# Top-two routed low-rank experts and a sign-matrix feed-forward with residual

A Trainium2 kernel in raw Bass, and a series of changes to it. Each change is traced through the code, then its result is given.

The kernel forms `m_full` from `W`, `sign` and a softplus scale plus an identity, then multiplies each tile of `x` by one wide matrix that holds router, low-rank and folded columns. Every fp32 operand of a `matmul` call is split into a high and a low FP32R part, and the tensor engine sums three products per chunk in a ring of four pairs of PSUM banks. The vector engine transposes inputs and computes the top-two gate, the scalar engine makes high parts and copies results out, gpsimd makes low parts, and the sync queue stores most of the results. Counting semaphores order all of it: each tile adds one to `xt_lo_made`, `ht_lo_made`, `y_summed` and `y_copied`. The last two tiles are computed by `finish`, which also borrows three free PSUM banks as `p_ht` for transposes of `h_gated`.

## The inputs

The reference program's inputs, by name, type and shape:

~~~text
x: float32 [128, 32, 512]
itok_B_0_7: int32 [128]
L0_cond_W: float32 [512, 512]
L0_cond_Wr: float32 [8, 512]
L0_cond_A: float32 [8, 16, 512]
L0_cond_B: float32 [8, 512, 16]
L0_ffn_sign: float32 [512, 512]
L0_ffn_scale: float32 []
~~~

## The kernel

This version passes the check below.

~~~python
import concourse.bass as bass
from concourse import mybir
from contextlib import ExitStack
FP32 = mybir.dt.float32
BF16 = mybir.dt.bfloat16
FP32R = mybir.dt.float32r
INT32 = mybir.dt.int32
UINT32 = mybir.dt.uint32
ALU = mybir.AluOpType
ACT = mybir.ActivationFunctionType
P = 128
Q = 32
LANG_BIAS = 5.0
SCALING = 32.0 / 16.0
def adaln_ffn_kernel(nc: bass.Bass, x, lang_ids, W, Wr, A, B, sign, scale, out):
    BATCH, TILES, D = x.shape
    O = W.shape[0]
    E, R = A.shape[0], A.shape[1]
    ER = E * R
    NQ = P // Q
    KC = D // P
    OC = O // P
    HEAD = E + ER
    WIDE = HEAD + D
    Y0 = D // 2
    BANKS = ((0, 0, HEAD + Y0), (1, HEAD + Y0, WIDE))
    assert BATCH == P and ER == P and D % (NQ * Q) == 0 and HEAD + Y0 <= 512 and O == KC * P
    WARM_UPS = 19
    HALF = D // 2
    EARLY = 1
    RING = 4
    x_load = x.rearrange("(g b) t (i c) -> i b t g c", b=Q, i=NQ)
    w_load = W.rearrange("(j p) d -> p j d", p=P)
    sign_load = sign.rearrange("(j p) n -> p j n", p=P)
    a_load = A.rearrange("e r d -> (e r) d").rearrange("(g b) (i c) -> i b g c", b=Q, i=NQ)
    wr_load = Wr.rearrange("e (i c) -> i e c", i=NQ)
    b_load = B.rearrange("e (j p) r -> j p e r", p=P)
    ctx = ExitStack()
    with ctx:
        def sb(name, shape, dt=FP32):
            return ctx.enter_context(nc.sbuf_tensor(name, shape, dt))
        def sem(name):
            return ctx.enter_context(nc.semaphore(name))
        w_in = sb("w_in", [P, OC, D])
        sign_in = sb("sign_in", [P, OC, D])
        a_in = sb("a_in", [P, NQ, P])
        wr_in = sb("wr_in", [P, P])
        at = sb("at", [P, NQ, KC, Q])
        wrt = sb("wrt", [P, KC, Q])
        b_in = sb("b_in", [P, OC, E, R])
        id_rows = sb("id_rows", [P, Q], INT32)
        ids_in = sb("ids_in", [P, Q], INT32)
        scale_rows = sb("scale_rows", [P, 1])
        scale_spread = sb("scale_spread", [P, Q])
        scale_in = sb("scale_in", [P, Q])
        w_hi = sb("w_hi", [P, OC, KC, NQ, Q], FP32R)
        w_lo = sb("w_lo", [P, OC, KC, NQ, Q], FP32R)
        sign_hi = sb("sign_hi", [P, OC, D], FP32R)
        sign_lo = sb("sign_lo", [P, OC, D], FP32R)
        b_hi = sb("b_hi", [P, OC, E, R], FP32R)
        b_lo = sb("b_lo", [P, OC, E, R], FP32R)
        wide_hi = sb("wide_hi", [P, KC, WIDE], FP32R)
        wide_lo = sb("wide_lo", [P, KC, WIDE], FP32R)
        m_full = sb("m_full", [P, KC, D])
        b2_hi = sb("b2_hi", [P, D], FP32R)
        b2_lo = sb("b2_lo", [P, D], FP32R)
        ident = sb("ident", [P, P])
        eye = sb("eye", [P, KC, D])
        expert_no_int = sb("expert_no_int", [P, E], INT32)
        expert_no = sb("expert_no", [P, E])
        lang = sb("lang", [P, 1])
        bias = sb("bias", [P, E])
        sp = sb("sp", [P, 12])
        exp_neg = sb("exp_neg", [P, 1])
        ln_one = sb("ln_one", [P, 1])
        x_in = [sb(f"x_in{n}", [P, NQ, P]) for n in range(RING)]
        xt = [sb(f"xt{n}", [P, NQ, KC, Q]) for n in range(RING)]
        xt_hi = [sb(f"xt_hi{n}", [P, KC, P], FP32R) for n in range(RING)]
        xt_lo = [sb(f"xt_lo{n}", [P, KC, P], FP32R) for n in range(RING)]
        logits = sb("logits", [P, E])
        top = sb("top", [P, 8])
        top_at = sb("top_at", [P, 8], UINT32)
        top_no = sb("top_no", [P, 2])
        e2 = sb("e2", [P, 1])
        denom = sb("denom", [P, 1])
        rdenom = sb("rdenom", [P, 1])
        second = sb("second", [P, E])
        gate = sb("gate", [P, E])
        h_gated = [sb(f"h_gated{n}", [P, ER]) for n in range(RING)]
        h_moved = [sb(f"h_moved{n}", [P, NQ, Q]) for n in range(RING)]
        ht = sb("ht", [ER, NQ, Q])
        ht_hi = sb("ht_hi", [ER, P], FP32R)
        ht_lo = sb("ht_lo", [ER, P], FP32R)
        y = [sb(f"y{n}", [P, D]) for n in range(RING)]
        pair = [[ctx.enter_context(nc.psum_tensor(f"pair{n}{k}", [P, 512], FP32)) for k in range(2)]
                for n in range(RING)]
        p_b2 = pair[3][0]
        p_m = [pair[1][0], pair[1][1], pair[2][0], pair[2][1]]
        p_ht = {TILES - 3: pair[(TILES - 1) % RING][1], TILES - 2: pair[(TILES - 4) % RING][0],
                TILES - 1: pair[(TILES - 4) % RING][1]}
        a_loaded = sem("a_loaded")
        wr_loaded = sem("wr_loaded")
        w_loaded = [sem(f"w_loaded{j}") for j in range(OC)]
        sign_loaded = [sem(f"sign_loaded{j}") for j in range(OC)]
        b_loaded = sem("b_loaded")
        scale_loaded = sem("scale_loaded")
        ids_loaded = sem("ids_loaded")
        zeroed = sem("zeroed")
        ident_made = sem("ident_made")
        eye_made = sem("eye_made")
        experts_numbered = sem("experts_numbered")
        vec_done = sem("vec_done")
        rows_zeroed = sem("rows_zeroed")
        ids_turned = sem("ids_turned")
        ids_cast = sem("ids_cast")
        bias_made = sem("bias_made")
        exp_neg_made = sem("exp_neg_made")
        neg_abs_made = sem("neg_abs_made")
        ln_one_made = sem("ln_one_made")
        softplus_made = sem("softplus_made")
        wr_zeroed = sem("wr_zeroed")
        head_turned = sem("head_turned")
        head_hi_made = sem("head_hi_made")
        head_lo_made = sem("head_lo_made")
        first_half_made = sem("first_half_made")
        first_sign_made = sem("first_sign_made")
        w_hi_made = sem("w_hi_made")
        early_sign_hi_made = sem("early_sign_hi_made")
        sign_hi_made = sem("sign_hi_made")
        w_lo_made = sem("w_lo_made")
        sign_lo_made = sem("sign_lo_made")
        b_hi_made = sem("b_hi_made")
        b_lo_made = sem("b_lo_made")
        m_summed = sem("m_summed")
        m_full_made = sem("m_full_made")
        m_hi_made = sem("m_hi_made")
        m_lo_made = sem("m_lo_made")
        m_lo_second_made = sem("m_lo_second_made")
        b2_summed = sem("b2_summed")
        b2_hi_made = sem("b2_hi_made")
        b2_lo_made = sem("b2_lo_made")
        x_loaded = [sem(f"x_loaded{n}") for n in range(RING)]
        y_stored = [sem(f"y_stored{n}") for n in range(RING)]
        xt_made = sem("xt_made")
        xt_hi_made = sem("xt_hi_made")
        xt_lo_made = sem("xt_lo_made")
        head_ready = sem("head_ready")
        wide_done = sem("wide_done")
        logits_made = sem("logits_made")
        top_made = sem("top_made")
        top_at_made = sem("top_at_made")
        top_no_made = sem("top_no_made")
        e2_made = sem("e2_made")
        denom_made = sem("denom_made")
        rdenom_made = sem("rdenom_made")
        second_made = sem("second_made")
        gate_made = sem("gate_made")
        h_gated_made = sem("h_gated_made")
        h_arrived = [sem(f"h_arrived{n}") for n in range(RING)]
        ht_made = sem("ht_made")
        ht_turned = sem("ht_turned")
        ht_hi_made = sem("ht_hi_made")
        ht_lo_made = sem("ht_lo_made")
        y_summed = sem("y_summed")
        y_copied = sem("y_copied")
        y_first_copied = sem("y_first_copied")
        last_summed = sem("last_summed")
        last_copied = sem("last_copied")
        last_stored = sem("last_stored")
        block = ctx.enter_context(nc.Block())
        def slot(r, d=0):
            return (r + d) % RING
        def turn(q, r, d=0):
            return q + (r + d) // RING
        LEAD = 2
        LAG = 3
        LATE = TILES - 3
        FIRST = LAG + RING
        LOOPS = (TILES - LEAD - RING - FIRST) // RING
        AFTER = FIRST + RING * LOOPS
        def steps(eng, step, end=TILES + LAG):
            for s in range(FIRST):
                step(s // RING, s % RING, s)
            with eng.Fori(1, 1 + LOOPS) as q:
                for r in range(FIRST - RING, FIRST):
                    step(q, r, None)
            for s in range(AFTER, end):
                step(s // RING, s % RING, s)
        def has(s, d):
            return s is None or 0 <= s + d < TILES
        @block.sync
        def _(sp_eng):
            def load(q, r, t):
                for i in range(NQ):
                    sp_eng.dma_start(x_in[r % RING][Q * i:Q * i + Q, :, :], x_load[i, :, t, :, :])\
                        .then_inc(x_loaded[r % RING], 16)
            def store(q, r, d):
                sp_eng.wait_ge(y_copied, RING * q + r + d + 1)
                sp_eng.dma_start(out[:, RING * q + r + d, :], y[slot(r, d)][:, :])\
                    .then_inc(y_stored[slot(r, d)], 16)
            def store_last():
                n = (TILES - 1) % RING
                sp_eng.wait_ge(last_copied, 1)
                sp_eng.dma_start(out[:, TILES - 1, 0:Y0], y[n][:, 0:Y0]).then_inc(last_stored, 16)
            for j in range(OC):
                sp_eng.dma_start(w_in[:, j, :], w_load[:, j, :]).then_inc(w_loaded[j], 16)
                if j == 1:
                    sp_eng.wait_ge(rows_zeroed, 2)
                    sp_eng.dma_start(scale_rows[0:P:Q, :], scale.partition_broadcast(NQ)).then_inc(scale_loaded, 16)
            sp_eng.dma_start(sign_in[:, OC - 1, :], sign_load[:, OC - 1, :]).then_inc(sign_loaded[OC - 1], 16)
            load(0, 0, 0)
            for i in range(NQ):
                sp_eng.dma_start(a_in[Q * i:Q * i + Q, :, :], a_load[i, :, :, :]).then_inc(a_loaded, 16)
            for j in range(OC):
                sp_eng.dma_start(b_in[:, j, :, :], b_load[j, :, :, :]).then_inc(b_loaded, 16)
            for t in range(1, RING):
                load(0, t, t)
            for t in range(RING, RING + 2):
                sp_eng.wait_ge(xt_made, t - RING + 1)
                load(1, t - RING, t)
            def move_h(q, r, d):
                n = slot(r, d)
                sp_eng.wait_ge(h_gated_made, RING * q + r + d + 1)
                for i in range(NQ):
                    sp_eng.dma_start(h_moved[n][Q * i:Q * i + Q, :, :], h_gated[n][:, Q * i:Q * i + Q])\
                        .then_inc(h_arrived[n], 16)
            def turnover(q, r, s):
                if s is None or 0 <= s - LEAD - 1 < LATE:
                    move_h(q, r, -LEAD - 1)
                if s is None or s >= LAG + LEAD:
                    store(q, r, -LAG - LEAD)
            for s in range(LAG + LEAD):
                turnover(s // RING, s % RING, s)
            loops = (LATE - LAG) // RING
            with sp_eng.Fori(1, 1 + loops) as q:
                for r in range(LAG + LEAD - RING, LAG + LEAD):
                    turnover(q, r, None)
            for s in range(LAG + LEAD + RING * loops, TILES + LAG + LEAD - 1):
                turnover(s // RING, s % RING, s)
            store_last()
            sp_eng.wait_ge(last_stored, 16)
            for n in range(RING):
                sp_eng.wait_ge(y_stored[n], 16 * len(range(n, TILES, RING)))
        @block.gpsimd
        def _(pool):
            nc.gpsimd.iota(expert_no_int[:, :], [[1, E]], base=0, channel_multiplier=0)\
                .then_inc(experts_numbered, 1)
            pool.wait_ge(zeroed, 2)
            nc.gpsimd.affine_select(out=ident[:, :], in_=ident[:, :], compare_op=ALU.not_equal, fill=1.0,
                                    base=0, pattern=[[-1, P]], channel_multiplier=1).then_inc(ident_made, 1)
            for j in range(KC):
                part = eye[:, j, :].rearrange("p (i k a) -> p i k a", i=NQ, k=KC)[:, :, j, :]
                nc.gpsimd.affine_select(out=part, in_=part, compare_op=ALU.not_equal, fill=1.0, base=0,
                                        pattern=[[-Q, NQ], [-1, Q]], channel_multiplier=1)\
                    .then_inc(eye_made, 1)
            for j in range(OC):
                if j < EARLY:
                    pool.wait_ge(early_sign_hi_made, j + 1)
                else:
                    pool.wait_ge(sign_hi_made, j - EARLY + 1)
                nc.gpsimd.tensor_tensor(sign_lo[:, j, :], sign_in[:, j, :], sign_hi[:, j, :].bitcast(FP32),
                                        ALU.subtract).then_inc(sign_lo_made, 1)
            def low_x(q, r, d):
                pool.wait_ge(xt_hi_made, RING * q + r + d + 1)
                n = slot(r, d)
                nc.gpsimd.tensor_tensor(xt_lo[n][:, :, :].rearrange("p j (g b) -> p g j b", g=NQ),
                                        xt[n][:, :, :, :],
                                        xt_hi[n][:, :, :].bitcast(FP32).rearrange("p j (g b) -> p g j b", g=NQ),
                                        ALU.subtract).then_inc(xt_lo_made, 1)
            low_x(0, 0, 0)
            pool.wait_ge(ids_turned, 1)
            pool.wait_ge(experts_numbered, 1)
            nc.gpsimd.tensor_copy(expert_no[:, :], expert_no_int[:, :]).then_inc(ids_cast, 1)
            nc.gpsimd.tensor_copy(lang[:, :], ids_in[:, 0:1]).then_inc(ids_cast, 1)
            pool.wait_ge(ids_cast, 2)
            nc.gpsimd.tensor_scalar(bias[:, :], expert_no[:, :], lang[:, 0:1], LANG_BIAS,
                                    ALU.is_equal, ALU.mult).then_inc(bias_made, 1)
            pool.wait_ge(m_hi_made, 2)
            nc.gpsimd.tensor_tensor(wide_lo[:, 1, HEAD:WIDE], m_full[:, 1, :],
                                    wide_hi[:, 1, HEAD:WIDE].bitcast(FP32), ALU.subtract)\
                .then_inc(m_lo_second_made, 1)
            low_x(0, 1, 0)
            def step(q, r, s):
                if has(s, LEAD):
                    low_x(q, r, LEAD)
            steps(pool, step)
        @block.scalar
        def _(act):
            for j in range(OC - 1):
                act.dma_start(sign_in[:, j, :], sign_load[:, j, :]).then_inc(sign_loaded[j], 16)
            nc.scalar.preload_act_table_set("natural_log_exp_and_others")
            for j in range(OC):
                act.wait_ge(w_loaded[j], 16)
                w_parts = w_in[:, j, :].rearrange("p (i k a) -> p k i a", i=NQ, k=KC)
                if j == 0:
                    nc.scalar.activation(w_hi[:, 0, 0:2, :, :], w_parts[:, 0:2, :, :], ACT.Copy)\
                        .then_inc(first_half_made, 1)
                    nc.scalar.activation(w_hi[:, 0, 2:KC, :, :], w_parts[:, 2:KC, :, :], ACT.Copy)\
                        .then_inc(w_hi_made, 1)
                else:
                    nc.scalar.activation(w_hi[:, j, :, :, :], w_parts, ACT.Copy).then_inc(w_hi_made, 1)
                if j >= EARLY:
                    act.wait_ge(sign_loaded[j], 16)
                    nc.scalar.activation(sign_hi[:, j, :], sign_in[:, j, :], ACT.Copy).then_inc(sign_hi_made, 1)
                if j == 2:
                    act.wait_ge(neg_abs_made, 1)
                    nc.scalar.activation(exp_neg[:, :], sp[:, 0:1], ACT.Exp).then_inc(exp_neg_made, 1)
                    act.wait_ge(exp_neg_made, 1)
                    nc.scalar.activation(ln_one[:, :], exp_neg[:, :], ACT.Ln, bias=1.0).then_inc(ln_one_made, 1)
            def high_x(q, r, d, first=False):
                n = slot(r, d)
                act.wait_ge(xt_made, RING * q + r + d + 1)
                if not first:
                    act.wait_ge(wide_done, RING * q + r + d + 1 - RING)
                nc.scalar.activation(xt_hi[n][:, :, :].rearrange("p j (g b) -> p g j b", g=NQ),
                                     xt[n][:, :, :, :], ACT.Copy).then_inc(xt_hi_made, 1)
            act.wait_ge(wr_zeroed, 1)
            act.wait_ge(rows_zeroed, 1)
            for i in range(NQ):
                act.dma_start(wr_in[Q * i:Q * i + E, :], wr_load[i, :, :]).then_inc(wr_loaded, 16)
            act.dma_start(id_rows[0:P:Q, :], lang_ids.rearrange("(g b) -> g b", g=NQ)).then_inc(ids_loaded, 16)
            high_x(0, 0, 0, first=True)
            act.wait_ge(b_loaded, 16 * OC)
            nc.scalar.activation(b_hi[:, :, :, :], b_in[:, :, :, :],
                                 ACT.Copy).then_inc(b_hi_made, 1)
            act.wait_ge(head_turned, 1)
            nc.scalar.activation(wide_hi[:, :, E:HEAD].rearrange("p j (g b) -> p g j b", g=NQ), at[:, :, :, :],
                                 ACT.Copy).then_inc(head_hi_made, 1)
            act.wait_ge(head_turned, 2)
            nc.scalar.activation(wide_hi[:, :, 0:E], wrt[:, :, 0:E], ACT.Copy).then_inc(head_hi_made, 1)
            for k in range(KC):
                act.wait_ge(m_full_made, k + 1)
                nc.scalar.activation(wide_hi[:, k, HEAD:WIDE], m_full[:, k, :], ACT.Copy).then_inc(m_hi_made, 1)
            def load(q, r, d):
                n = slot(r, d)
                act.wait_ge(xt_made, RING * q + r + d + 1 - RING)
                for i in range(NQ):
                    act.dma_start(x_in[n][Q * i:Q * i + Q, :, :], x_load[i, :, RING * q + r + d, :, :])\
                        .then_inc(x_loaded[n], 16)
            high_x(0, 1, 0, first=True)
            act.wait_ge(softplus_made, 1)
            act.wait_ge(b2_summed, 1)
            nc.scalar.activation(b2_hi[:, :], p_b2[:, :], ACT.Copy, scale=sp[:, 11:12]).then_inc(b2_hi_made, 1)
            def high_h(done, late):
                if late is None:
                    act.wait_ge(ht_made, done - LAG + 1)
                    nc.scalar.activation(ht_hi[:, :].rearrange("p (b g) -> p g b", g=NQ), ht[:, :, :], ACT.Copy)\
                        .then_inc(ht_hi_made, 1)
                else:
                    act.wait_ge(ht_turned, late - LATE + 1)
                    act.wait_ge(y_summed, late)
                    nc.scalar.activation(ht_hi[:, :], p_ht[late][:, 0:P], ACT.Copy).then_inc(ht_hi_made, 1)
            def step(q, r, s):
                if s is None or 0 <= s - LAG < LATE:
                    high_h(RING * q + r, None)
                if has(s, -1):
                    act.wait_ge(top_made, RING * q + r)
                    nc.scalar.activation(e2[:, :], top[:, 0:1], ACT.Exp, bias=top[:, 1:2], scale=-1.0)\
                        .then_inc(e2_made, 1)
                if s != 0 and has(s, 1 + RING):
                    load(q, r, 1 + RING)
                if s in (TILES - 1, TILES, TILES + 1):
                    high_h(s, s - 2)
                if has(s, -LAG):
                    n = slot(r, -LAG)
                    act.wait_ge(y_summed, RING * q + r - LAG + 1)
                    if s is None or s - LAG >= RING:
                        act.wait_ge(y_stored[n], 16 * turn(q, r, -LAG))
                    if s != TILES - 1 + LAG:
                        nc.scalar.activation(y[n][:, 0:Y0], pair[n][0][:, HEAD:HEAD + Y0], ACT.Copy)\
                            .then_inc(y_first_copied, 1)
                    nc.scalar.activation(y[n][:, Y0:D], pair[n][1][:, 0:D - Y0], ACT.Copy).then_inc(y_copied, 1)
                if has(s, LEAD):
                    high_x(q, r, LEAD, first=(s is not None and s + LEAD < RING))
            steps(act, step)
            act.wait_ge(y_copied, TILES)
            act.dma_start(out[:, TILES - 1, Y0:D], y[(TILES - 1) % RING][:, Y0:D])\
                .then_inc(y_stored[(TILES - 1) % RING], 16)
        @block.vector
        def _(dve):
            chain = [0]
            def link(ins):
                chain[0] += 1
                ins.then_inc(vec_done, 1)
                dve.wait_ge(vec_done, chain[0])
            nc.vector.memset(id_rows[:, :], 0).then_inc(rows_zeroed, 1)
            nc.vector.memset(scale_rows[:, :], 0.0).then_inc(rows_zeroed, 1)
            nc.vector.memset(scale_spread[:, :], 0.0).then_inc(rows_zeroed, 1)
            nc.vector.memset(ident[:, :], 0.0).then_inc(zeroed, 1)
            nc.vector.memset(wr_in[:, :], 0.0).then_inc(wr_zeroed, 1)
            nc.vector.memset(eye[:, :, :], 0.0).then_inc(zeroed, 1)
            def low_w(j):
                dve.wait_ge(w_hi_made, j + 1)
                nc.vector.tensor_tensor(w_lo[:, j, :, :, :],
                                        w_in[:, j, :].rearrange("p (i k a) -> p k i a", i=NQ, k=KC),
                                        w_hi[:, j, :, :, :].bitcast(FP32), ALU.subtract).then_inc(w_lo_made, 1)
            def turn_x(q, r, d, first=False):
                n = slot(r, d)
                dve.wait_ge(x_loaded[n], 16 * NQ * (turn(q, r, d) + 1))
                if not first:
                    dve.wait_ge(xt_lo_made, RING * q + r + d + 1 - RING)
                nc.vector.transpose(xt[n][:, :, :, :].rearrange("p g j b -> p (g j b)"),
                                    x_in[n][:, :, :].rearrange("p g c -> p (g c)")).then_inc(xt_made, 1)
            for j in range(EARLY):
                dve.wait_ge(sign_loaded[j], 16)
                nc.vector.tensor_copy(sign_hi[:, j, 0:HALF], sign_in[:, j, 0:HALF]).then_inc(first_sign_made, 1)
                nc.vector.tensor_copy(sign_hi[:, j, HALF:D], sign_in[:, j, HALF:D]).then_inc(early_sign_hi_made, 1)
                low_w(j)
            low_w(1)
            dve.wait_ge(scale_loaded, 16)
            dve.wait_ge(rows_zeroed, 3)
            link(nc.vector.tensor_scalar(scale_spread[:, :], scale_spread[:, :], scale_rows[:, 0:1], None, ALU.add))
            link(nc.vector.transpose(scale_in[:, :], scale_spread[:, :]))
            nc.vector.tensor_scalar(sp[:, 0:1], scale_in[:, 0:1], -1.0, scale_in[:, 0:1], ALU.mult, ALU.min)\
                .then_inc(neg_abs_made, 1)
            low_w(2)
            dve.wait_ge(exp_neg_made, 1)
            link(nc.vector.tensor_scalar(sp[:, 1:2], exp_neg[:, :], 1.0, None, ALU.add))
            link(nc.vector.tensor_scalar(sp[:, 2:3], sp[:, 1:2], -1.0, None, ALU.add))
            link(nc.vector.tensor_scalar(sp[:, 3:4], sp[:, 2:3], 0.0, sp[:, 2:3], ALU.is_equal, ALU.add))
            link(nc.vector.reciprocal(sp[:, 4:5], sp[:, 3:4]))
            dve.wait_ge(ln_one_made, 1)
            link(nc.vector.tensor_scalar(sp[:, 5:6], sp[:, 2:3], 0.0, ln_one[:, 0:1], ALU.is_equal, ALU.add))
            link(nc.vector.tensor_scalar(sp[:, 6:7], sp[:, 5:6], sp[:, 4:5], exp_neg[:, 0:1], ALU.mult, ALU.mult))
            link(nc.vector.tensor_scalar(sp[:, 10:11], scale_in[:, 0:1], 0.0, sp[:, 6:7], ALU.max, ALU.add))
            nc.vector.tensor_scalar(sp[:, 11:12], sp[:, 10:11], SCALING, None, ALU.mult).then_inc(softplus_made, 1)
            softplus = sp[:, 10:11]
            low_w(3)
            turn_x(0, 0, 0, first=True)
            dve.wait_ge(a_loaded, 16 * NQ)
            nc.vector.transpose(at[:, :, :, :].rearrange("p g j b -> p (g j b)"),
                                a_in[:, :, :].rearrange("p g c -> p (g c)")).then_inc(head_turned, 1)
            dve.wait_ge(wr_loaded, 16 * NQ)
            nc.vector.transpose(wrt[:, :, :].rearrange("p j b -> p (j b)"), wr_in[:, :]).then_inc(head_turned, 1)
            dve.wait_ge(ids_loaded, 16)
            nc.vector.transpose(ids_in[:, :], id_rows[:, :]).then_inc(ids_turned, 1)
            dve.wait_ge(eye_made, KC)
            def fold(k):
                dve.wait_ge(m_summed, k + 1)
                nc.vector.scalar_tensor_tensor(m_full[:, k, :], p_m[k][:, :], softplus, eye[:, k, :],
                                               ALU.mult, ALU.add).then_inc(m_full_made, 1)
            def low_m(k):
                dve.wait_ge(m_hi_made, k + 1)
                nc.vector.tensor_tensor(wide_lo[:, k, HEAD:WIDE], m_full[:, k, :],
                                        wide_hi[:, k, HEAD:WIDE].bitcast(FP32), ALU.subtract).then_inc(m_lo_made, 1)
            fold(0)
            dve.wait_ge(b_hi_made, 1)
            nc.vector.tensor_tensor(b_lo[:, :, :, :], b_in[:, :, :, :],
                                    b_hi[:, :, :, :].bitcast(FP32), ALU.subtract).then_inc(b_lo_made, 1)
            dve.wait_ge(head_hi_made, 2)
            nc.vector.tensor_tensor(wide_lo[:, :, 0:E], wrt[:, :, 0:E], wide_hi[:, :, 0:E].bitcast(FP32),
                                    ALU.subtract)
            nc.vector.tensor_tensor(wide_lo[:, :, E:HEAD].rearrange("p j (g b) -> p g j b", g=NQ), at[:, :, :, :],
                                    wide_hi[:, :, E:HEAD].bitcast(FP32).rearrange("p j (g b) -> p g j b", g=NQ),
                                    ALU.subtract).then_inc(head_lo_made, 1)
            fold(1)
            fold(2)
            fold(3)
            turn_x(0, 1, 0, first=True)
            low_m(0)
            low_m(2)
            low_m(3)
            def low_b2():
                dve.wait_ge(b2_hi_made, 1)
                nc.vector.scalar_tensor_tensor(b2_lo[:, :], p_b2[:, :], sp[:, 11:12], b2_hi[:, :].bitcast(FP32),
                                               ALU.mult, ALU.subtract).then_inc(b2_lo_made, 1)
            def low_h(done, late):
                dve.wait_ge(ht_hi_made, done - LAG + 1 if late is None else late + 1)
                if late is None:
                    nc.vector.tensor_tensor(ht_lo[:, :].rearrange("p (b g) -> p g b", g=NQ), ht[:, :, :],
                                            ht_hi[:, :].bitcast(FP32).rearrange("p (b g) -> p g b", g=NQ),
                                            ALU.subtract).then_inc(ht_lo_made, 1)
                else:
                    nc.vector.tensor_tensor(ht_lo[:, :], p_ht[late][:, 0:P], ht_hi[:, :].bitcast(FP32),
                                            ALU.subtract).then_inc(ht_lo_made, 1)
            def turn_h(q, r, s):
                n = slot(r, -LAG)
                dve.wait_ge(h_arrived[n], 16 * NQ * (turn(q, r, -LAG) + 1))
                nc.vector.transpose(ht[:, :, :].rearrange("p g b -> p (g b)"),
                                    h_moved[n][:, :, :].rearrange("p g c -> p (g c)")).then_inc(ht_made, 1)
            def step(q, r, s):
                done = RING * q + r
                n = slot(r, -1)
                if s == 1:
                    dve.wait_ge(bias_made, 1)
                if has(s, -1):
                    dve.wait_ge(head_ready, done)
                    nc.vector.tensor_tensor(logits[:, :], pair[n][0][:, 0:E], bias[:, :], ALU.add)\
                        .then_inc(logits_made, 1)
                    dve.wait_ge(logits_made, done)
                if s is None or 0 <= s - LAG < LATE:
                    turn_h(q, r, s)
                if s == TILES:
                    low_h(done, TILES - 3)
                if has(s, -1):
                    nc.vector.max(top[:, :], logits[:, :]).then_inc(top_made, 1)
                if s is None or 0 <= s - LAG < LATE:
                    low_h(done, None)
                if has(s, -1):
                    dve.wait_ge(top_made, done)
                if has(s, LEAD) and s != 1:
                    turn_x(q, r, LEAD, first=(s is not None and s + LEAD < RING))
                if has(s, -1):
                    nc.vector.max_index(top_at[:, :], top[:, :], logits[:, :]).then_inc(top_at_made, 1)
                if has(s, -1):
                    dve.wait_ge(top_at_made, done)
                    nc.vector.tensor_copy(top_no[:, :], top_at[:, 0:2]).then_inc(top_no_made, 1)
                    dve.wait_ge(e2_made, done)
                    nc.vector.tensor_scalar(denom[:, :], e2[:, :], 1.0, None, ALU.add).then_inc(denom_made, 1)
                    dve.wait_ge(top_no_made, done)
                    nc.vector.tensor_scalar(second[:, :], expert_no[:, :], top_no[:, 1:2], e2[:, 0:1],
                                            ALU.is_equal, ALU.mult).then_inc(second_made, 1)
                    dve.wait_ge(denom_made, done)
                    nc.vector.reciprocal(rdenom[:, :], denom[:, :]).then_inc(rdenom_made, 1)
                    if s == TILES:
                        low_h(done, TILES - 2)
                    dve.wait_ge(second_made, done)
                    nc.vector.scalar_tensor_tensor(gate[:, :], expert_no[:, :], top_no[:, 0:1], second[:, :],
                                                   ALU.is_equal, ALU.add).then_inc(gate_made, 1)
                    dve.wait_ge(rdenom_made, done)
                    dve.wait_ge(gate_made, done)
                    nc.vector.scalar_tensor_tensor(
                        h_gated[n][:, :].rearrange("p (e r) -> p e r", e=E),
                        pair[n][0][:, E:HEAD].rearrange("p (e r) -> p e r", e=E), rdenom[:, 0:1],
                        gate[:, :].unsqueeze(2).to_broadcast([P, E, R]), ALU.mult, ALU.mult)\
                        .then_inc(h_gated_made, 1)
                if s == 1:
                    turn_x(q, r, LEAD, first=True)
                    low_b2()
                if s == TILES + 1:
                    low_h(done, TILES - 1)
                if s == TILES - 1 + LAG:
                    n = (TILES - 1) % RING
                    dve.wait_ge(last_summed, 1)
                    dve.wait_ge(y_stored[n], 16 * turn(q, r, -LAG))
                    nc.vector.tensor_copy(y[n][:, 0:Y0], pair[n][0][:, HEAD:HEAD + Y0]).then_inc(last_copied, 1)
            steps(dve, step)
        @block.tensor
        def _(pe):
            def three(out_ap, l_hi, l_lo, r_hi, r_lo, start, stop):
                nc.tensor.matmul(out_ap, l_hi, r_hi, start=start, stop=False, skip_group_check=True)
                nc.tensor.matmul(out_ap, l_hi, r_lo, start=False, stop=False, skip_group_check=True)
                return nc.tensor.matmul(out_ap, l_lo, r_hi, start=False, stop=stop, skip_group_check=True)
            for _ in range(WARM_UPS):
                nc.tensor.matmul(p_b2[:, 0:2 * P], nc.const_aps.tensor(1.0, [P, P], BF16),
                                 nc.const_aps.tensor(1.0, [P, 2 * P], BF16), start=True, stop=True)
            w_cols = lambda part, j, k: part[:, j, k, :, :].rearrange("p i a -> p (i a)")
            def high_high(j):
                pe.wait_ge(w_hi_made, j + 1)
                if j < EARLY:
                    pe.wait_ge(early_sign_hi_made, j + 1)
                else:
                    pe.wait_ge(sign_hi_made, j - EARLY + 1)
                for k in range(KC):
                    nc.tensor.matmul(p_m[k][:, :], w_cols(w_hi, j, k), sign_hi[:, j, :], start=(j == 0), stop=False,
                                     skip_group_check=True)
            def low_high(j):
                pe.wait_ge(w_lo_made, j + 1)
                for k in range(KC):
                    nc.tensor.matmul(p_m[k][:, :], w_cols(w_lo, j, k), sign_hi[:, j, :], start=False, stop=False,
                                     skip_group_check=True)
            def high_low(j):
                pe.wait_ge(sign_lo_made, j + 1)
                for k in range(KC):
                    nc.tensor.matmul(p_m[k][:, :], w_cols(w_hi, j, k), sign_lo[:, j, :], start=False, stop=False,
                                     skip_group_check=True)
            pe.wait_ge(first_half_made, 1)
            pe.wait_ge(first_sign_made, 1)
            for k in range(KC):
                if k == 2:
                    pe.wait_ge(w_hi_made, 1)
                nc.tensor.matmul(p_m[k][:, 0:HALF], w_cols(w_hi, 0, k), sign_hi[:, 0, 0:HALF], start=True, stop=False,
                                 skip_group_check=True)
            pe.wait_ge(early_sign_hi_made, 1)
            for k in range(KC):
                nc.tensor.matmul(p_m[k][:, HALF:D], w_cols(w_hi, 0, k), sign_hi[:, 0, HALF:D], start=False, stop=False,
                                 skip_group_check=True)
            low_high(0)
            high_high(1)
            high_low(0)
            low_high(1)
            high_low(1)
            high_high(2)
            low_high(2)
            high_low(2)
            pe.wait_ge(w_hi_made, OC)
            pe.wait_ge(sign_hi_made, OC - EARLY)
            pe.wait_ge(w_lo_made, OC)
            pe.wait_ge(sign_lo_made, OC)
            for k in range(KC):
                three(p_m[k][:, :], w_cols(w_hi, OC - 1, k), w_cols(w_lo, OC - 1, k),
                      sign_hi[:, OC - 1, :], sign_lo[:, OC - 1, :], False, True).then_inc(m_summed, 1)
            pe.wait_ge(b_hi_made, 1)
            for j in range(OC):
                for part in (sign_hi, sign_lo):
                    nc.tensor.matmul(p_b2[:, :], b_hi[:, j, :, :].rearrange("p e r -> p (e r)"), part[:, j, :],
                                     start=(j == 0 and part is sign_hi), stop=False, skip_group_check=True)
            pe.wait_ge(b_lo_made, 1)
            for j in range(OC):
                last = nc.tensor.matmul(p_b2[:, :], b_lo[:, j, :, :].rearrange("p e r -> p (e r)"), sign_hi[:, j, :],
                                        start=False, stop=(j == OC - 1), skip_group_check=True)
            last.then_inc(b2_summed, 1)
            def wide(r, chunks, cols, opens=False, signals=False):
                n = slot(r)
                for k in chunks:
                    for l, w in ((xt_hi[n], wide_hi), (xt_hi[n], wide_lo), (xt_lo[n], wide_hi)):
                        for bank, lo, hi in cols:
                            at0 = lo - BANKS[bank][1]
                            last = nc.tensor.matmul(pair[n][bank][:, at0:at0 + hi - lo], l[:, k, :], w[:, k, lo:hi],
                                                    start=(opens and k == 0 and l is xt_hi[n] and w is wide_hi),
                                                    stop=False, skip_group_check=True)
                            if signals and k == KC - 1 and l is xt_lo[n]:
                                last.then_inc((head_ready, wide_done)[bank], 1)
                return last
            def first_tile():
                for l, w in ((xt_hi[0], wide_hi), (xt_lo[0], wide_hi), (xt_hi[0], wide_lo)):
                    if w is wide_hi and l is xt_hi[0]:
                        pe.wait_ge(head_hi_made, 2)
                    elif w is wide_hi:
                        pe.wait_ge(xt_lo_made, 1)
                    else:
                        pe.wait_ge(head_lo_made, 1)
                    for k in range(KC):
                        if w is wide_hi and l is xt_hi[0]:
                            pe.wait_ge(m_hi_made, k + 1)
                        elif w is wide_lo and k == 1:
                            pe.wait_ge(m_lo_second_made, 1)
                        elif w is wide_lo:
                            pe.wait_ge(m_lo_made, (1, 0, 2, 3)[k])
                        for bank, lo, hi in BANKS:
                            last = nc.tensor.matmul(pair[0][bank][:, 0:hi - lo], l[:, k, :], w[:, k, lo:hi],
                                                    start=(k == 0 and w is wide_hi and l is xt_hi[0]), stop=False,
                                                    skip_group_check=True)
                            if w is wide_lo and k == KC - 1:
                                last.then_inc((head_ready, wide_done)[bank], 1)
            def lora(n, banks):
                for l, w, stop in ((ht_hi, b2_hi, False), (ht_hi, b2_lo, False), (ht_lo, b2_hi, True)):
                    for bank in banks:
                        o = pair[n][bank][:, (HEAD, 0)[bank]:(HEAD + Y0, D - Y0)[bank]]
                        last = nc.tensor.matmul(o, l[:, :], w[:, (0, Y0)[bank]:(Y0, D)[bank]],
                                                start=False, stop=stop, skip_group_check=True)
                return last
            def turn_h(tile):
                pe.wait_ge(h_gated_made, tile + 1)
                nc.tensor.transpose(p_ht[tile][:, 0:P], h_gated[tile % RING][:, :], ident[:, :]).then_inc(ht_turned, 1)
            def step(q, r, s):
                done = RING * q + r
                if s == 0:
                    first_tile()
                elif has(s, 0):
                    pe.wait_ge(xt_lo_made, done + 1)
                    if s is None or s >= RING:
                        pe.wait_ge(y_copied, done - RING + 1)
                    if s == RING - 1:
                        pe.wait_ge(b2_lo_made, 1)
                    wide(r, range(KC // 2), BANKS, opens=True)
                if has(s, -LAG):
                    pe.wait_ge(ht_lo_made, done - LAG + 1)
                    lora(slot(r, -LAG), (0, 1)).then_inc(y_summed, 1)
                if s != 0 and has(s, 0):
                    wide(r, range(KC // 2, KC), BANKS, signals=True)
            def finish(s):
                before, r = (s - 1) % RING, s % RING
                first, second = range(KC // 2), range(KC // 2, KC)
                pe.wait_ge(xt_lo_made, s)
                pe.wait_ge(y_first_copied, s - RING)
                wide(before, range(KC - 1), (BANKS[0],), opens=True)
                pe.wait_ge(ht_lo_made, s - 3)
                lora((s - 4) % RING, (0, 1)).then_inc(y_summed, 1)
                wide(before, [KC - 1], (BANKS[0],)).then_inc(head_ready, 1)
                pe.wait_ge(xt_lo_made, s + 1)
                pe.wait_ge(y_first_copied, s - RING + 1)
                wide(r, range(KC - 1), (BANKS[0],), opens=True)
                pe.wait_ge(ht_lo_made, s - 2)
                lora((s - 3) % RING, (0, 1)).then_inc(y_summed, 1)
                pe.wait_ge(y_copied, s - RING + 1)
                turn_h(s - 2)
                wide(r, [KC - 1], (BANKS[0],)).then_inc(head_ready, 1)
                pe.wait_ge(y_copied, s - RING)
                wide(before, first, (BANKS[1],), opens=True)
                pe.wait_ge(ht_lo_made, s - 1)
                lora((s - 2) % RING, (0, 1)).then_inc(y_summed, 1)
                pe.wait_ge(y_copied, s - 2)
                turn_h(s - 1)
                wide(before, second, (BANKS[1],))
                wide(r, first, (BANKS[1],), opens=True)
                pe.wait_ge(ht_lo_made, s)
                lora(before, (0, 1)).then_inc(y_summed, 1)
                turn_h(s)
                wide(r, second, (BANKS[1],))
                pe.wait_ge(ht_lo_made, s + 1)
                lora(r, (0,)).then_inc(last_summed, 1)
                lora(r, (1,)).then_inc(y_summed, 1)
            pe.wait_ge(ident_made, 1)
            steps(pe, step, TILES - 2)
            finish(TILES - 1)
_INS = ['x', 'itok_B_0_7', 'L0_cond_W', 'L0_cond_Wr', 'L0_cond_A', 'L0_cond_B', 'L0_ffn_sign', 'L0_ffn_scale']
def kernel(**inputs):
    import numpy as _np
    import concourse.bacc as _bacc
    from concourse import mybir as _mybir
    from concourse.bass_utils import run_bass_kernel_spmd as _run
    nc = _bacc.Bacc("TRN2", target_bir_lowering=False, num_devices=1)
    arrays, args = {}, []
    for name in _INS:
        a = _np.ascontiguousarray(inputs[name])
        if a.ndim == 0:
            a = a.reshape(1)
        arrays[f"in_{name}"] = a
        args.append(nc.dram_tensor(f"in_{name}", a.shape, _mybir.dt.from_np(a.dtype), kind="ExternalInput").ap())
    x = inputs['x']
    args.append(nc.dram_tensor("out", x.shape, _mybir.dt.from_np(_np.dtype("float32")), kind="ExternalOutput").ap())
    adaln_ffn_kernel(nc, *args)
    r = _run(nc, [arrays], core_ids=[0])
    return r.results[0]["out"]
~~~

## The check

Each version is built for the chip and then run in the instruction-level simulator with its race detector on. The run must end, and the outputs must be finite and agree with the reference within bounds. A version can fail by a data race (a PSUM bank conflict among them), a semaphore race, a deadlock, NaN or inf, wrong values, a read of memory that it has not written, or a refusal by the build. The simulator fills memory that was never written with NaN and refuses most reads of bytes that still belong to an earlier tile.

## Change 1, to the kernel above

~~~diff
--- before.py
+++ after.py
@@ -91,6 +91,8 @@
         ht = sb("ht", [ER, NQ, Q])
         ht_hi = sb("ht_hi", [ER, P], FP32R)
         ht_lo = sb("ht_lo", [ER, P], FP32R)
+        ht_hi_last = sb("ht_hi_last", [ER, P], FP32R)
+        ht_lo_last = sb("ht_lo_last", [ER, P], FP32R)
         y = [sb(f"y{n}", [P, D]) for n in range(RING)]
         pair = [[ctx.enter_context(nc.psum_tensor(f"pair{n}{k}", [P, 512], FP32)) for k in range(2)]
                 for n in range(RING)]
@@ -279,8 +281,11 @@
             nc.gpsimd.tensor_tensor(wide_lo[:, 1, HEAD:WIDE], m_full[:, 1, :],
                                     wide_hi[:, 1, HEAD:WIDE].bitcast(FP32), ALU.subtract)\
                 .then_inc(m_lo_second_made, 1)
+            pool.wait_ge(m_lo_made, KC - 1)
             low_x(0, 1, 0)
             def step(q, r, s):
+                if s == 0:
+                    pool.wait_ge(gate_made, 1)
                 if has(s, LEAD):
                     low_x(q, r, LEAD)
             steps(pool, step)
@@ -348,8 +353,11 @@
                         .then_inc(ht_hi_made, 1)
                 else:
                     act.wait_ge(ht_turned, late - LATE + 1)
-                    act.wait_ge(y_summed, late)
-                    nc.scalar.activation(ht_hi[:, :], p_ht[late][:, 0:P], ACT.Copy).then_inc(ht_hi_made, 1)
+                    if late == TILES - 1:
+                        nc.scalar.activation(ht_hi_last[:, :], p_ht[late][:, 0:P], ACT.Copy).then_inc(ht_hi_made, 1)
+                    else:
+                        act.wait_ge(y_summed, late)
+                        nc.scalar.activation(ht_hi[:, :], p_ht[late][:, 0:P], ACT.Copy).then_inc(ht_hi_made, 1)
             def step(q, r, s):
                 if s is None or 0 <= s - LAG < LATE:
                     high_h(RING * q + r, None)
@@ -470,6 +478,9 @@
                     nc.vector.tensor_tensor(ht_lo[:, :].rearrange("p (b g) -> p g b", g=NQ), ht[:, :, :],
                                             ht_hi[:, :].bitcast(FP32).rearrange("p (b g) -> p g b", g=NQ),
                                             ALU.subtract).then_inc(ht_lo_made, 1)
+                elif late == TILES - 1:
+                    nc.vector.tensor_tensor(ht_lo_last[:, :], p_ht[late][:, 0:P], ht_hi_last[:, :].bitcast(FP32),
+                                            ALU.subtract).then_inc(ht_lo_made, 1)
                 else:
                     nc.vector.tensor_tensor(ht_lo[:, :], p_ht[late][:, 0:P], ht_hi[:, :].bitcast(FP32),
                                             ALU.subtract).then_inc(ht_lo_made, 1)
@@ -534,6 +545,8 @@
                     dve.wait_ge(last_summed, 1)
                     dve.wait_ge(y_stored[n], 16 * turn(q, r, -LAG))
                     nc.vector.tensor_copy(y[n][:, 0:Y0], pair[n][0][:, HEAD:HEAD + Y0]).then_inc(last_copied, 1)
+                    dve.wait_ge(y_summed, TILES)
+                    nc.vector.tensor_copy(y[n][:, Y0:Y0 + P], pair[n][1][:, 0:P]).then_inc(last_copied, 1)
             steps(dve, step)
         @block.tensor
         def _(pe):
@@ -600,10 +613,12 @@
                 last = nc.tensor.matmul(p_b2[:, :], b_lo[:, j, :, :].rearrange("p e r -> p (e r)"), sign_hi[:, j, :],
                                         start=False, stop=(j == OC - 1), skip_group_check=True)
             last.then_inc(b2_summed, 1)
-            def wide(r, chunks, cols, opens=False, signals=False):
+            def wide(r, chunks, cols, opens=False, signals=False, low_after_high=False):
                 n = slot(r)
                 for k in chunks:
                     for l, w in ((xt_hi[n], wide_hi), (xt_hi[n], wide_lo), (xt_lo[n], wide_hi)):
+                        if low_after_high and k == 0 and l is xt_lo[n]:
+                            pe.wait_ge(xt_lo_made, r + 1)
                         for bank, lo, hi in cols:
                             at0 = lo - BANKS[bank][1]
                             last = nc.tensor.matmul(pair[n][bank][:, at0:at0 + hi - lo], l[:, k, :], w[:, k, lo:hi],
@@ -633,8 +648,8 @@
                                                     skip_group_check=True)
                             if w is wide_lo and k == KC - 1:
                                 last.then_inc((head_ready, wide_done)[bank], 1)
-            def lora(n, banks):
-                for l, w, stop in ((ht_hi, b2_hi, False), (ht_hi, b2_lo, False), (ht_lo, b2_hi, True)):
+            def lora(n, banks, h_hi=ht_hi, h_lo=ht_lo):
+                for l, w, stop in ((h_hi, b2_hi, False), (h_hi, b2_lo, False), (h_lo, b2_hi, True)):
                     for bank in banks:
                         o = pair[n][bank][:, (HEAD, 0)[bank]:(HEAD + Y0, D - Y0)[bank]]
                         last = nc.tensor.matmul(o, l[:, :], w[:, (0, Y0)[bank]:(Y0, D)[bank]],
@@ -648,12 +663,15 @@
                 if s == 0:
                     first_tile()
                 elif has(s, 0):
-                    pe.wait_ge(xt_lo_made, done + 1)
+                    if s == 1:
+                        pe.wait_ge(xt_hi_made, 2)
+                    else:
+                        pe.wait_ge(xt_lo_made, done + 1)
                     if s is None or s >= RING:
                         pe.wait_ge(y_copied, done - RING + 1)
                     if s == RING - 1:
                         pe.wait_ge(b2_lo_made, 1)
-                    wide(r, range(KC // 2), BANKS, opens=True)
+                    wide(r, range(KC // 2), BANKS, opens=True, low_after_high=(s == 1))
                 if has(s, -LAG):
                     pe.wait_ge(ht_lo_made, done - LAG + 1)
                     lora(slot(r, -LAG), (0, 1)).then_inc(y_summed, 1)
@@ -684,13 +702,13 @@
                 turn_h(s - 1)
                 wide(before, second, (BANKS[1],))
                 wide(r, first, (BANKS[1],), opens=True)
+                turn_h(s)
                 pe.wait_ge(ht_lo_made, s)
                 lora(before, (0, 1)).then_inc(y_summed, 1)
-                turn_h(s)
                 wide(r, second, (BANKS[1],))
                 pe.wait_ge(ht_lo_made, s + 1)
-                lora(r, (0,)).then_inc(last_summed, 1)
-                lora(r, (1,)).then_inc(y_summed, 1)
+                lora(r, (0,), ht_hi_last, ht_lo_last).then_inc(last_summed, 1)
+                lora(r, (1,), ht_hi_last, ht_lo_last).then_inc(y_summed, 1)
             pe.wait_ge(ident_made, 1)
             steps(pe, step, TILES - 2)
             finish(TILES - 1)
~~~

The change adds `ht_hi_last` and `ht_lo_last`, moves `turn_h(s)` earlier, retimes `low_x` and tile 1's start, and has the vector engine also copy part of `pair[n][1]` into `y[n]`. Two things are to be checked: whether that copy is ordered against the scalar `activation` and final `dma_start` on the same bytes, and whether `turn_h(s)` writes an already copied-out bank.

In step `TILES - 1 + LAG` the scalar engine waits for `y_summed` at `TILES`, then reads `pair[n][1][:, 0:D - Y0]` into `y[n][:, Y0:D]`. In the same step the vector engine passes `dve.wait_ge(y_summed, TILES)` and reads `pair[n][1][:, 0:P]` into `y[n][:, Y0:Y0 + P]`. Both use slot `(TILES - 1) % RING`. One `lora` increment releases both; the vector copy waits on no `y_copied`, and the scalar copy waits on no `last_copied`. Two engines thus read one PSUM bank across all partitions with no order between them. The Trainium skill's PSUM page counts read against read as a collision that the hardware does not arbitrate.

The diff holds a second fault: both copies write `y[n][:, Y0:Y0 + P]`, and the scalar `dma_start` waits only for `y_copied`. The bank reads come before those writes and that store, so the bank is met first.

`turn_h(s)` writes `pair[(TILES - 4) % RING][1]` after `pe.wait_ge(y_copied, s - 2)`, which covers its previous tile `s - 3`. That place holds; the shared bank is a data race.

Verdict: it fails with a data race.

Result: the version failed with a data race.

~~~text
PsumBankConflict: PSUM bank conflict (core 0): Activation READ(pair31) and the earlier DVE READ(pair31) both use PSUM bank 7, partitions 0-31, and nothing orders them: the earlier instruction is DVE instruction #420 and engine Activation is only synchronized with DVE instructions through #418. Two engines may not access one 2048-byte PSUM bank within the same 32-partition quadrant at the same time, reads included and whether or not their bytes overlap (here partitions 0-127 on DVE and 0-127 on Activation): the bank is one single-ported RAM per partition and the hardware does not arbitrate. On trn2 the NEFF runs to completion and NRT reports TRAINIUM_NC_ERROR_TYPE_PSUM_COLLISION (NRT_EXEC_COMPLETED_WITH_ERR, code 1004), a colliding read can return corrupted data and a colliding Activation or DVE write is mostly dropped; measured for every pairing of a PE write, an Activation read or write and a DVE read or write in one block, clean across quadrants and across banks. Order the two with a semaphore wait, or put them on different banks. (neuron-cc's scheduler fences such pairs, in a pass concourse does not run; Tile serializes the accesses to each PSUM bank.)
[cut]
~~~

## Change 2, to the kernel above

~~~diff
--- before.py
+++ after.py
@@ -91,6 +91,8 @@
         ht = sb("ht", [ER, NQ, Q])
         ht_hi = sb("ht_hi", [ER, P], FP32R)
         ht_lo = sb("ht_lo", [ER, P], FP32R)
+        ht_hi_last = sb("ht_hi_last", [ER, P], FP32R)
+        ht_lo_last = sb("ht_lo_last", [ER, P], FP32R)
         y = [sb(f"y{n}", [P, D]) for n in range(RING)]
         pair = [[ctx.enter_context(nc.psum_tensor(f"pair{n}{k}", [P, 512], FP32)) for k in range(2)]
                 for n in range(RING)]
@@ -279,8 +281,11 @@
             nc.gpsimd.tensor_tensor(wide_lo[:, 1, HEAD:WIDE], m_full[:, 1, :],
                                     wide_hi[:, 1, HEAD:WIDE].bitcast(FP32), ALU.subtract)\
                 .then_inc(m_lo_second_made, 1)
+            pool.wait_ge(m_lo_made, KC - 1)
             low_x(0, 1, 0)
             def step(q, r, s):
+                if s == 0:
+                    pool.wait_ge(gate_made, 1)
                 if has(s, LEAD):
                     low_x(q, r, LEAD)
             steps(pool, step)
@@ -348,8 +353,11 @@
                         .then_inc(ht_hi_made, 1)
                 else:
                     act.wait_ge(ht_turned, late - LATE + 1)
-                    act.wait_ge(y_summed, late)
-                    nc.scalar.activation(ht_hi[:, :], p_ht[late][:, 0:P], ACT.Copy).then_inc(ht_hi_made, 1)
+                    if late == TILES - 1:
+                        nc.scalar.activation(ht_hi_last[:, :], p_ht[late][:, 0:P], ACT.Copy).then_inc(ht_hi_made, 1)
+                    else:
+                        act.wait_ge(y_summed, late)
+                        nc.scalar.activation(ht_hi[:, :], p_ht[late][:, 0:P], ACT.Copy).then_inc(ht_hi_made, 1)
             def step(q, r, s):
                 if s is None or 0 <= s - LAG < LATE:
                     high_h(RING * q + r, None)
@@ -469,6 +477,9 @@
                 if late is None:
                     nc.vector.tensor_tensor(ht_lo[:, :].rearrange("p (b g) -> p g b", g=NQ), ht[:, :, :],
                                             ht_hi[:, :].bitcast(FP32).rearrange("p (b g) -> p g b", g=NQ),
+                                            ALU.subtract).then_inc(ht_lo_made, 1)
+                elif late == TILES - 1:
+                    nc.vector.tensor_tensor(ht_lo_last[:, :], p_ht[late][:, 0:P], ht_hi_last[:, :].bitcast(FP32),
                                             ALU.subtract).then_inc(ht_lo_made, 1)
                 else:
                     nc.vector.tensor_tensor(ht_lo[:, :], p_ht[late][:, 0:P], ht_hi[:, :].bitcast(FP32),
@@ -600,10 +611,12 @@
                 last = nc.tensor.matmul(p_b2[:, :], b_lo[:, j, :, :].rearrange("p e r -> p (e r)"), sign_hi[:, j, :],
                                         start=False, stop=(j == OC - 1), skip_group_check=True)
             last.then_inc(b2_summed, 1)
-            def wide(r, chunks, cols, opens=False, signals=False):
+            def wide(r, chunks, cols, opens=False, signals=False, low_after_high=False):
                 n = slot(r)
                 for k in chunks:
                     for l, w in ((xt_hi[n], wide_hi), (xt_hi[n], wide_lo), (xt_lo[n], wide_hi)):
+                        if low_after_high and k == 0 and l is xt_lo[n]:
+                            pe.wait_ge(xt_lo_made, r + 1)
                         for bank, lo, hi in cols:
                             at0 = lo - BANKS[bank][1]
                             last = nc.tensor.matmul(pair[n][bank][:, at0:at0 + hi - lo], l[:, k, :], w[:, k, lo:hi],
@@ -633,8 +646,8 @@
                                                     skip_group_check=True)
                             if w is wide_lo and k == KC - 1:
                                 last.then_inc((head_ready, wide_done)[bank], 1)
-            def lora(n, banks):
-                for l, w, stop in ((ht_hi, b2_hi, False), (ht_hi, b2_lo, False), (ht_lo, b2_hi, True)):
+            def lora(n, banks, h_hi=ht_hi, h_lo=ht_lo):
+                for l, w, stop in ((h_hi, b2_hi, False), (h_hi, b2_lo, False), (h_lo, b2_hi, True)):
                     for bank in banks:
                         o = pair[n][bank][:, (HEAD, 0)[bank]:(HEAD + Y0, D - Y0)[bank]]
                         last = nc.tensor.matmul(o, l[:, :], w[:, (0, Y0)[bank]:(Y0, D)[bank]],
@@ -648,12 +661,15 @@
                 if s == 0:
                     first_tile()
                 elif has(s, 0):
-                    pe.wait_ge(xt_lo_made, done + 1)
+                    if s == 1:
+                        pe.wait_ge(xt_hi_made, 2)
+                    else:
+                        pe.wait_ge(xt_lo_made, done + 1)
                     if s is None or s >= RING:
                         pe.wait_ge(y_copied, done - RING + 1)
                     if s == RING - 1:
                         pe.wait_ge(b2_lo_made, 1)
-                    wide(r, range(KC // 2), BANKS, opens=True)
+                    wide(r, range(KC // 2), BANKS, opens=True, low_after_high=(s == 1))
                 if has(s, -LAG):
                     pe.wait_ge(ht_lo_made, done - LAG + 1)
                     lora(slot(r, -LAG), (0, 1)).then_inc(y_summed, 1)
@@ -684,13 +700,13 @@
                 turn_h(s - 1)
                 wide(before, second, (BANKS[1],))
                 wide(r, first, (BANKS[1],), opens=True)
+                turn_h(s)
                 pe.wait_ge(ht_lo_made, s)
                 lora(before, (0, 1)).then_inc(y_summed, 1)
-                turn_h(s)
                 wide(r, second, (BANKS[1],))
                 pe.wait_ge(ht_lo_made, s + 1)
-                lora(r, (0,)).then_inc(last_summed, 1)
-                lora(r, (1,)).then_inc(y_summed, 1)
+                lora(r, (0,), ht_hi_last, ht_lo_last).then_inc(last_summed, 1)
+                lora(r, (1,), ht_hi_last, ht_lo_last).then_inc(y_summed, 1)
             pe.wait_ge(ident_made, 1)
             steps(pe, step, TILES - 2)
             finish(TILES - 1)
~~~

The change gives the last tile its own `ht_hi_last` and `ht_lo_last`, moves `turn_h(s)` ahead of `lora(before, ...)`, delays two `low_x` calls, and starts tile 1 on `xt_hi_made`. Two things are to be checked: whether `h_gated_made` can reach `turn_h(s)`'s count before that `lora` runs, and whether the `gate_made` and `m_lo_made` waits are satisfiable without the `low_x` calls they hold.

With `s` as `TILES - 1`, `turn_h(s)` needs `h_gated_made` at `TILES`, posted in vector step `TILES`. That step needs both late `head_ready` increments, already issued, and `low_h(done, TILES - 2)`, which waits for `ht_hi_made` at `TILES - 1`. The scalar engine posts that after `ht_turned` 2 and `y_summed` `TILES - 2`. `turn_h(s - 1)` gives the first and `lora((s - 2) % RING, (0, 1))` the second, both ahead of `turn_h(s)`. `lora(before, (0, 1))` gives `TILES - 1`, which this path never asks for. The last tile's parts go to `ht_hi_last` and `ht_lo_last`, so that `lora` keeps its operands. The bank that `turn_h(s)` writes, `pair[(TILES - 4) % RING][1]`, last held tile `s - 3`, whose copy-out `pe.wait_ge(y_copied, s - 2)` covers.

`m_lo_made` reaches `KC - 1`, 3, through `low_m(0)`, `low_m(2)` and `low_m(3)`, which themselves wait only for `m_hi_made`; no wait ahead of them on the vector queue needs a held `low_x`. `gate_made` 1 needs `bias_made` and `first_tile`, which takes `low_x(0, 0, 0)` and `m_lo_second_made` from gpsimd; gpsimd issues all three before either new wait. Tile 2's `turn_x` has `first=True`, so it waits for no low part. Tile 1 starts on `xt_hi_made` 2, and `pe.wait_ge(xt_lo_made, r + 1)` asks for 2 before its first `xt_lo` matmul.

Verdict: it passes the check.

Result: the version passed the check.

## Change 3, on top of change 2

~~~diff
--- before.py
+++ after.py
@@ -703,9 +703,10 @@
                 turn_h(s)
                 pe.wait_ge(ht_lo_made, s)
                 lora(before, (0, 1)).then_inc(y_summed, 1)
-                wide(r, second, (BANKS[1],))
+                wide(r, second[:1], (BANKS[1],))
                 pe.wait_ge(ht_lo_made, s + 1)
                 lora(r, (0,), ht_hi_last, ht_lo_last).then_inc(last_summed, 1)
+                wide(r, second[1:], (BANKS[1],))
                 lora(r, (1,), ht_hi_last, ht_lo_last).then_inc(y_summed, 1)
             pe.wait_ge(ident_made, 1)
             steps(pe, step, TILES - 2)
~~~

The change splits the last tile's closing bank-1 `wide` call in two and issues the bank-0 `lora`, with its `ht_lo_made` wait, between the halves. Two things are to be checked: whether `ht_lo_made` can reach `s + 1` without the matmuls now behind that wait, and whether bank 0 of `pair[r]` holds its complete sum when `last_summed` is incremented.

`ht_lo_made` reaches `s + 1`, which is `TILES`, in vector step `TILES + 1` through `low_h(done, TILES - 1)`. It waits for `ht_hi_made` at `TILES`, which the scalar engine posts after `ht_turned` 3, from `turn_h(s)`. That call precedes the split. The scalar copy queued before it needs `y_summed` at `TILES - 2`, given by `lora((s - 2) % RING, (0, 1))`. `second` is `range(2, 4)`, so only chunk 3 of bank 1 moves behind the wait, and nothing on this path waits for that chunk.

Bank 0 of `pair[r]` received chunks 0 to 2 in `wide(r, range(KC - 1), (BANKS[0],), opens=True)` and chunk 3 in the `[KC - 1]` call, 12 matmuls, all earlier. The bank-0 `lora` adds three and signals on its last. The Trainium skill's TensorE page states that matmuls complete in program order, so the sum is complete at `last_summed`.

The moved chunk writes the other bank while the vector engine reads bank 0, has `start=False`, and precedes the bank-1 `lora` that raises `y_summed` to `TILES`.

Verdict: it passes the check.

Result: the version passed the check.
